# A change to a kernel

A Trainium2 kernel in Tile. Each change is traced through the code before it is run; then its result is given, and at the end why.

## The inputs

From the reference program:

~~~python
kernel_name = 'mk_decoder_preln_d1_seqx_r8_2adb53'
~~~

The reference program's inputs, by name, type and shape:

~~~text
x: float32 [32, 64, 512]
ctx_4096: float32 [32, 64, 512]
pos_BxS2: int32 [32, 64]
mask_BxSxS2_ik0: int32 [32, 64, 64]
L0_attn_in_proj_w: float32 [512, 2048]
L0_attn_conv_w: float32 [1024, 4]
L0_attn_conv_b: float32 [1024]
L0_attn_x_proj_w: float32 [64, 1024]
L0_attn_dt_proj_w: float32 [1024, 32]
L0_attn_dt_bias: float32 [1024]
L0_attn_A_log: float32 [1024, 16]
L0_attn_D_param: float32 [1024]
L0_attn_out_proj_w: float32 [512, 1024]
L0_attn_dt_ln_w: float32 [32]
L0_attn_B_ln_w: float32 [16]
L0_attn_C_ln_w: float32 [16]
L0_xattn_Wq: float32 [512, 4096]
L0_xattn_Wk: float32 [512, 1024]
L0_xattn_Wv: float32 [512, 1024]
L0_xattn_Wo: float32 [4096, 512]
L0_ffn_A_w: float32 [512, 512]
L0_ffn_B_w: float32 [512, 512]
L0_ffn_Wq_w: float32 [16, 512]
L0_ffn_keys: float32 [64, 16]
~~~

## The kernel

This version passes the check below. Parts that the changes do not touch are left out, as marked.

~~~python
import math
from contextlib import ExitStack
import concourse.bass as bass
import concourse.tile as tile
from concourse import mybir
from concourse.masks import make_identity
from concourse._compat import with_exitstack
F32 = mybir.dt.float32
F32R = mybir.dt.float32r
I32 = mybir.dt.int32
AF = mybir.ActivationFunctionType
ALU = mybir.AluOpType
AX = mybir.AxisListType
PSUM = bass.MemoryType.PSUM
DRAM = bass.MemoryType.DRAM
P = 128
NB = 32
S = 64
D = 512
T = NB * S
DIN = 1024
NST = 16
DTR = 32
KT = D // P
CH = DIN // P
HEADS = 32
KVH = 8
HD = 128
NEXP = 64
RANK = 8
LOGSET = "natural_log_exp_and_others"
GM = 256
NBM = GM // S
NTM = GM // P
NBLK = GM // 32
NE = 5
LAG = 2
LAG_O = 1
NSTK = 3
NSM = (0, 2)
NWO = 7
PRE = (0, 0, 2, 0)
POST = (1, 3, 2, 3)
NKV = (2, 2, 2, 2)
KVA = 5
LQ = 2
LO = 4
ORDER = 'S0 S1 Q Q T0 T1 Q O0 Q O1'
NWQ = 6
NSTG = 4
KVF = 1
GA = 512
NBA = GA // S
NTA = GA // P
# ... lines 55 to 80 left out
):
    nc = tc.nc
    PE, DVE, ACT, POOL, SP = nc.tensor, nc.vector, nc.scalar, nc.gpsimd, nc.sync
    dram = ctx.enter_context(tc.tile_pool(name="dram", bufs=1, space=DRAM))
    x1_d = dram.tile([T, D], F32, name="x1_d")
    k_d = dram.tile([KVH, HD, T], F32, name="k_d")
    v_d = dram.tile([T // P, P, KVH * HD], F32, name="v_d")
    hl_d = dram.tile([2 * HEADS + 2 * KT, P, 2, D], F32, name="hl_d")
    cs_d = dram.tile([2, P, T], F32, name="cs_d")
    kvw_d = dram.tile([2 * KVH, P, 2, KT, P], F32, name="kvw_d")
    const = ctx.enter_context(tc.tile_pool(name="const", bufs=1))
    ident = const.tile([P, P], F32, name="ident")
    make_identity(nc, ident)
    ACT.preload_act_table_set(LOGSET)
    def rsqrt_newton(pool, ms, n, tag):
        lg = pool.tile([P, n], F32, tag=tag + "_lg", name=tag + "_lg")
        ACT.activation(lg, ms, AF.Ln)
        r0 = pool.tile([P, n], F32, tag=tag + "_r0", name=tag + "_r0")
        ACT.activation(r0, lg, AF.Exp, scale=-0.5)
        t = pool.tile([P, n], F32, tag=tag + "_t", name=tag + "_t")
        DVE.tensor_tensor(t, r0, r0, ALU.mult)
        DVE.tensor_tensor(t, t, ms, ALU.mult)
        DVE.tensor_scalar(t, t, -0.5, 1.5, ALU.mult, ALU.add)
        r = pool.tile([P, n], F32, tag=tag + "_r", name=tag + "_r")
        DVE.tensor_tensor(r, r0, t, ALU.mult)
        return r
    def layernorm(pool, xts, tag):
        n = len(xts)
        mv = pool.tile([P, n, 2], F32, tag=tag + "_mv", name=tag + "_mv")
        for j, xt in enumerate(xts):
            st = pool.tile([P, 6], F32, tag=tag + "_st", name=tag + "_st")
            DVE.bn_stats(st, xt)
            DVE.bn_aggr(mv[:, j, :], st)
        var = pool.tile([P, n], F32, tag=tag + "_var", name=tag + "_var")
        DVE.tensor_scalar(var, mv[:, :, 1], 1e-5, None, ALU.add)
        rstd = rsqrt_newton(pool, var, n, tag)
        return mv, rstd
    def mamba():
        with ExitStack() as mctx:
            wp = mctx.enter_context(tc.tile_pool(name="m_w", bufs=1))
            p1 = mctx.enter_context(tc.tile_pool(name="m_p1", bufs=1))
            p2 = mctx.enter_context(tc.tile_pool(name="m_p2", bufs=2))
            ep = mctx.enter_context(tc.tile_pool(name="m_e", bufs=NE))
            ps_s = mctx.enter_context(tc.tile_pool(name="m_ps_s", bufs=2, space=PSUM))
            ps_m = mctx.enter_context(tc.tile_pool(name="m_ps_m", bufs=2, space=PSUM))
            ps_t = mctx.enter_context(tc.tile_pool(name="m_ps_t", bufs=1, space=PSUM))
            ps_d = mctx.enter_context(tc.tile_pool(name="m_ps_d", bufs=1, space=PSUM))
            nw = DTR + 2 * NST
            wx = wp.tile([P, CH, nw], F32, name="wx")
            SP.dma_start(wx, w_x)
            wdt = wp.tile([DTR + 1, DIN], F32, name="wdt")
            SP.dma_start(wdt, w_dt)
            cw = wp.tile([P, CH, 4], F32, name="cw")
            SP.dma_start(cw, conv_w)
            cb = wp.tile([P, CH], F32, name="cb")
            SP.dma_start(cb, conv_b)
            dp = wp.tile([P, CH], F32, name="dp")
            SP.dma_start(dp, d_par)
            lnw = wp.tile([P, nw], F32, name="lnw")
            SP.dma_start(lnw, ln_w.unsqueeze(0).broadcast_to([P, nw]))
            alog = wp.tile([P, CH * NST], F32, name="alog")
            SP.dma_start(alog, a_log)
            a_neg = wp.tile([P, CH * NST], F32, name="a_neg")
            ACT.activation(a_neg, alog, AF.Exp)
            DVE.tensor_scalar(a_neg, a_neg, -1.0, -1e-25, ALU.mult, ALU.min)
            identr = wp.tile([P, P], F32R, name="identr")
            ACT.activation(identr, ident, AF.Copy)
            sel = wp.tile([P, 4, 4, 32], F32, name="sel")
# ... lines 149 to 153 left out
            delta = wp.tile([P, 32], F32, name="delta")
# ... lines 155 to 157 left out
            hl = wp.tile([P, NBLK, 2, 2, 32], F32R, name="hl")
            POOL.memset(hl.bitcast(F32), 0.0)
            dtrT2 = []
            for i in range(2):
                t = wp.tile([DTR + 1, GM], F32, name=f"dtrT{i}")
                POOL.memset(t[DTR : DTR + 1, :], 1.0)
                dtrT2.append(t)
            class G:
                pass
            def front(g):
                v = G()
                v.g = g
                r0 = g * GM
                xts = []
                for j in range(NTM):
                    xt = p1.tile([P, D], F32, tag=f"xt{j}", name="xt", bufs=1)
                    SP.dma_start(xt, x[r0 + j * P : r0 + (j + 1) * P, :])
                    xts.append(xt)
                mv, rstd = layernorm(p2, xts, "mln")
                xnT = p2.tile([P, KT, GM], F32, tag="xnT", name="xnT", bufs=1)
                for j in range(NTM):
                    xn = p2.tile([P, D], F32, tag="ab", name="xn", bufs=1)
                    DVE.tensor_scalar(
                        xn, xts[j], mv[:, j, 0:1], rstd[:, j : j + 1], ALU.subtract, ALU.mult
                    )
                    pt = ps_t.tile([P, KT, P], F32, tag="pt", name="pt")
                    for k in range(KT):
                        PE.transpose(pt[:, k, :], xn[:, k * P : (k + 1) * P], ident)
                    ACT.activation(xnT[:, :, j * P : (j + 1) * P], pt, AF.Copy)
                yield v
                v.xc = p2.tile([P, CH, GM], F32, tag="xc", name="xc", bufs=2)
                for c2 in range(CH):
                    if c2 == CH // 2:
                        yield from dtbc(v)
                        v.zs = p2.tile([P, CH, GM], F32, tag="zs", name="zs", bufs=2)
                    pm = ps_m.tile([P, 2, NBM, S], F32, tag="pm", name="pm")
                    for h in range(2):
                        c = 2 * c2 + h
                        wi = p2.tile([P, KT, P], F32, tag="wi", name="wi", bufs=3)
                        SP.dma_start(wi, w_in[c])
                        for k in range(KT):
                            PE.matmul(
                                pm[:, h, :, :],
                                wi[:, k, :],
                                xnT[:, k, :],
                                start=(k == 0),
                                stop=(k == KT - 1),
# ... lines 205 to 237 left out
            def dtbc(v):
# ... lines 239 to 241 left out
                pp = ps_t.tile([P, NTM, nw], F32, tag="pt", name="pp")
# ... lines 243 to 251 left out
                ssm = p2.tile([P, NTM, nw], F32, tag="ssm", name="ssm")
                ACT.activation(ssm, pp, AF.Copy)
                sq = p2.tile([P, NTM, nw], F32, tag="sq", name="sq", bufs=1)
                DVE.tensor_tensor(sq, ssm, ssm, ALU.mult)
                ms = p2.tile([P, 3, NTM], F32, tag="ms", name="ms")
# ... lines 257 to 273 left out
                pd = ps_t.tile([DTR, NTM, P], F32, tag="pt", name="pd")
# ... lines 275 to 277 left out
                pc = ps_t.tile([NST, NTM, P], F32, tag="pt", name="pc")
                for j in range(NTM):
                    PE.transpose(pc[:, j, :], ssm[:, j, DTR + NST : nw], ident)
                cT = p2.tile([NST, GM], F32, tag="cT", name="cT", bufs=1)
                DVE.tensor_copy(cT, pc.rearrange("p a b -> p (a b)"))
                c_d = dram.tile([NBM, NST, S], F32, tag="c_d", name="c_d", bufs=2)
# ... lines 284 to 287 left out
                for b in range(NBM // 2):
                    cr = p2.tile([P, 2, NST, S], F32, tag="crep", name="crep", bufs=3)
# ... lines 290 to 293 left out
                pb = ps_t.tile([P, NTM, 4, NST], F32, tag="pt", name="pb")
# ... lines 295 to 303 left out
                bst = p2.tile([P, NBLK, NST], F32R, tag="bst", name="bst")
                pbv = pb.rearrange("p j q n -> p (j q) n")
                ACT.activation(bst, pbv, AF.Copy)
                DVE.tensor_tensor(
                    bst[64:128], pbv[64:128], bst[64:128].bitcast(F32), ALU.subtract
                )
                v.dgs = []
                for bk in range(NBLK):
                    dg = p2.tile([P, NST, 32], F32R, tag="dg", name="dg", bufs=12)
                    DVE.tensor_tensor(
                        dg,
                        bst[:, bk, :].bitcast(F32).unsqueeze(2).broadcast_to([P, NST, 32]),
                        delta.unsqueeze(1).broadcast_to([P, NST, 32]),
                        ALU.mult,
                    )
                    v.dgs.append(dg)
                yield v
            def prep(v, c2):
                pdt = ps_d.tile([P, 2, GM], F32, tag="pd", name="pdt")
# ... lines 323 to 331 left out
                ab = p2.tile([P, 2, GM], F32, tag="ab", name="ab", bufs=1)
                ACT.activation(ab, pdt, AF.Abs)
                ACT.activation(ab, ab, AF.Exp, scale=-1.0)
                w1 = p2.tile([P, 2, GM], F32, tag="w1", name="w1", bufs=1)
                ACT.activation(w1, ab, AF.Identity, bias=1.0)
                lg = p2.tile([P, 2, GM], F32, tag="lg", name="lg", bufs=1)
# ... lines 338 to 340 left out
                dt = p2.tile([P, 2, GM], F32, tag="dt", name="dt")
                DVE.scalar_tensor_tensor(dt, pdt, 0.0, lg, ALU.max, ALU.add)
                dtx = p2.tile([P, 2, GM], F32, tag="w1", name="dtx", bufs=1)
# ... lines 344 to 346 left out
                for h in range(2):
# ... lines 348 to 356 left out
                    st = p2.tile([P, NBLK, P], F32R, tag="st", name="st", bufs=NSTK)
                    for b4 in range(NBLK // 4):
                        pst = ps_d.tile([P, 4, P], F32R, tag="pd", name="pst")
# ... lines 360 to 367 left out
            def scan(v, c2, dt, sts):
                for h in range(2):
# ... lines 370 to 372 left out
                    for o in range(2):
                        e = ep.tile([P, NBM, 8, S], F32, tag="e", name="e")
# ... lines 375 to 382 left out
                        for b2 in range(NBM // 2):
                            pss = ps_s.tile([P, 2, 8, S], F32, tag="pss", name="pss")
# ... lines 385 to 419 left out
                    def fin(v=v, c=c, e0=es[0]):
                        ys = p2.tile([P, NBM, S], F32, tag="ys", name="ys")
                        ysf = ys.rearrange("p b t -> p (b t)")
                        if c % NSM[1] < NSM[0]:
                            py = ps_t.tile([P, NBM, S], F32, tag="pt", name="py")
# ... lines 425 to 441 left out
            def back(g, v):
                r0 = g * GM
                pos_ = [ps_m.tile([P, D], F32, tag="pm", name="po") for _ in range(NTM)]
                for c in range(CH):
                    wo = p2.tile([P, D], F32, tag="wo", name="wo", bufs=3)
# ... lines 447 to 455 left out
                for j in range(NTM):
                    xr = p2.tile([P, D], F32, tag="xr", name="xr", bufs=1)
                    SP.dma_start(xr, x[r0 + j * P : r0 + (j + 1) * P, :])
                    DVE.tensor_tensor(xr, pos_[j], xr, ALU.add)
                    SP.dma_start(x1_d[r0 + j * P : r0 + (j + 1) * P, :], xr)
            def kv_units(g):
                r0 = g * GM
                cx = p2.tile([P, 2, KT, GM], F32R, tag="cx", name="cx", bufs=1)
                for k2 in range(KT // 2):
                    stg = p2.tile([P, 2, GM], F32, tag="kvs", name="cstg", bufs=2)
                    SP.dma_start(
                        stg,
                        ctxT[k2 * 2 * P : (k2 + 1) * 2 * P, r0 : r0 + GM].rearrange(
                            "(k p) t -> p k t", p=P
                        ),
                    )
                    ks = slice(2 * k2, 2 * k2 + 2)
                    ACT.activation(cx[:, 0, ks, :], stg, AF.Copy)
                    DVE.tensor_tensor(
                        cx[:, 1, ks, :], stg, cx[:, 0, ks, :].bitcast(F32), ALU.subtract
                    )
                cs = p2.tile([P, NTM, 2, HD], F32, tag="kvs", name="cs", bufs=2)
                for j in range(NTM):
                    pi = p2.tile([P, 1], I32, tag="pi", name="pi")
                    SP.dma_start(pi, pos[r0 + j * P : r0 + (j + 1) * P].unsqueeze(1))
                    POOL.indirect_dma_start(
                        out=cs[:, j].rearrange("p a d -> p (a d)"),
                        out_offset=None,
                        in_=rope_tab,
                        in_offset=bass.IndirectOffsetOnAxis(ap=pi[:, 0:1], axis=0),
                    )
                pt = ps_m.tile([P, 2, NTM, P], F32, tag="pm", name="pcs")
                for j in range(NTM):
                    for i in range(2):
                        PE.transpose(pt[:, i, j, :], cs[:, j, i, :], ident)
                ct = p2.tile([P, 2, NTM * P], F32, tag="kvs", name="ct", bufs=2)
                ACT.activation(ct, pt.rearrange("p i j t -> p i (j t)"), AF.Copy)
                SP.dma_start(cs_d[:, :, r0 : r0 + GM].rearrange("i p t -> p i t"), ct)
                for u in range(KVH):
                    pm = ps_m.tile([P, 2, GM], F32, tag="pm", name="pkv")
                    for i in range(2):
                        w = p2.tile([P, 2, KT, P], F32R, tag="kvw", name="kvw", bufs=2)
                        if g == 0:
                            stg = p2.tile([P, KT, P], F32, tag="kvs", name="wstg", bufs=2)
                            SP.dma_start(stg, w_kv[2 * u + i])
                            ACT.activation(w[:, 0], stg, AF.Copy)
                            DVE.tensor_tensor(w[:, 1], stg, w[:, 0].bitcast(F32), ALU.subtract)
                            SP.dma_start(kvw_d[2 * u + i], w.bitcast(F32))
                        else:
                            SP.dma_start(w.bitcast(F32), kvw_d[2 * u + i])
                        if u < KVH // 2:
# ... lines 507 to 515 left out
                        else:
                            wv = w.rearrange("p a (k h) d -> p a k (h d)", h=2)
                            for j in range(NTM):
                                for k in range(2):
                                    for a, b in ((0, 0), (0, 1), (1, 0)):
                                        PE.matmul(
                                            pm[:, j, :],
                                            cx[:, a, 2 * i + k, j * P : (j + 1) * P],
                                            wv[:, b, k, :],
                                            start=(i + j + k + a + b == 0),
                                            stop=(i == 1 and j == 1 and k == 1 and a == 1),
                                        )
                    o = p2.tile([P, 2, GM], F32, tag="kvs", name="kvo", bufs=2)
                    ACT.activation(o, pm, AF.Copy)
                    if u < KVH // 2:
                        SP.dma_start(
                            k_d[2 * u : 2 * u + 2, :, r0 : r0 + GM].rearrange("h d t -> d h t"), o
                        )
                    else:
                        vs_ = slice((u - KVH // 2) * 2 * HD, (u - KVH // 2 + 1) * 2 * HD)
                        SP.dma_start(
                            v_d[g * NTM : (g + 1) * NTM, :, vs_].rearrange("j p d -> p j d"), o
                        )
                    yield
# ... lines 540 to 548 left out
            for k in range(ng * npair):
# ... lines 550 to 552 left out
                if g + 1 < ng:
                    for _ in range(PRE[c2]):
                        vs[g + 1] = next(gen)
                cur = nxt
                if k + 1 < ng * npair:
                    g1, c1 = divmod(k + 1, npair)
                    nxt = prep(vs[g1], c1)
                scan(vs[g], c2, *cur)
                if g + 1 < ng:
                    for _ in range(POST[c2]):
                        vs[g + 1] = next(gen)
                for _ in range(NKV[c2]):
                    next(kvg)
            while pend:
                pend.pop(0)()
    def attention():
        with ExitStack() as actx:
            wp = actx.enter_context(tc.tile_pool(name="a_w", bufs=1))
            p2 = actx.enter_context(tc.tile_pool(name="a_p2", bufs=2))
            ps_q = actx.enter_context(tc.tile_pool(name="a_ps_q", bufs=2, space=PSUM))
            ps_s = actx.enter_context(tc.tile_pool(name="a_ps_s", bufs=2, space=PSUM))
            ps_t = actx.enter_context(tc.tile_pool(name="a_ps_t", bufs=1, space=PSUM))
            ps_v = actx.enter_context(tc.tile_pool(name="a_ps_v", bufs=2, space=PSUM))
            ps_o = actx.enter_context(tc.tile_pool(name="a_ps_o", bufs=1, space=PSUM))
            WQ = SP
            fk = wp.tile([NST, NEXP], F32, name="fk")
            SP.dma_start(fk, f_k)
            neg = wp.tile([P, 1], F32, name="neg")
            DVE.memset(neg, -1e9 * math.sqrt(HD))
            SCALE = 1.0 / math.sqrt(HD)
            def load_w(g, j, src, tag, bufs):
                w = p2.tile([P, 2, D], F32R, tag=tag, name=tag, bufs=bufs)
                if g == 0:
                    stg = p2.tile([P, D], F32, tag="stg", name="stg", bufs=NSTG)
                    SP.dma_start(stg, src)
                    ACT.activation(w[:, 0], stg, AF.Copy)
                    POOL.tensor_tensor(w[:, 1], stg, w[:, 0].bitcast(F32), ALU.subtract)
                    WQ.dma_start(hl_d[j], w.bitcast(F32))
                else:
                    SP.dma_start(w.bitcast(F32), hl_d[j])
                return w[:, 0], w[:, 1]
            frs = wp.tile([P, KT, NST], F32, name="frs")
            SP.dma_start(frs, f_r)
            frh = wp.tile([P, KT, NST], F32R, name="frh")
            frl = wp.tile([P, KT, NST], F32R, name="frl")
            ACT.activation(frh, frs, AF.Copy)
            DVE.tensor_tensor(frl, frs, frh.bitcast(F32), ALU.subtract)
            def mm3(o, lh, ll, rh, rl, first, last):
                PE.matmul(o, lh, rh, start=first, stop=False)
                PE.matmul(o, lh, rl, start=False, stop=False)
                PE.matmul(o, ll, rh, start=False, stop=last)
            class G:
                pass
            def normed_T(v, tag):
                mv, rstd = layernorm(p2, v.accs, tag)
                hi = p2.tile([P, KT, GA], F32R, tag="xh", name="xh", bufs=2)
                lo = p2.tile([P, KT, GA], F32R, tag="xl", name="xl", bufs=2)
                for j in range(NTA):
                    xn = p2.tile([P, D], F32, tag="t1", name="xn", bufs=2)
                    DVE.tensor_scalar(
                        xn, v.accs[j], mv[:, j, 0:1], rstd[:, j : j + 1], ALU.subtract, ALU.mult
                    )
                    pt = ps_t.tile([P, KT, P], F32, tag="pt", name="pt")
                    for k in range(KT):
                        PE.transpose(pt[:, k, :], xn[:, k * P : (k + 1) * P], ident)
                    js = slice(j * P, (j + 1) * P)
                    ACT.activation(hi[:, :, js], pt, AF.Copy)
                    DVE.tensor_tensor(lo[:, :, js], pt, hi[:, :, js].bitcast(F32), ALU.subtract)
                return hi, lo
            def prelim(g):
                v = G()
                v.g = g
                r0 = g * GA
                b0 = g * NBA
                v.accs = []
                for j in range(NTA):
                    a = p2.tile([P, D], F32, tag=f"acc{j}", name="acc", bufs=2)
                    SP.dma_start(a, x1_d[r0 + j * P : r0 + (j + 1) * P, :])
                    v.accs.append(a)
                v.cosT = p2.tile([P, GA], F32, tag="cosT", name="cosT", bufs=2)
                v.sinT = p2.tile([P, GA], F32, tag="sinT", name="sinT", bufs=2)
                SP.dma_start(v.cosT, cs_d[0, :, r0 : r0 + GA])
                SP.dma_start(v.sinT, cs_d[1, :, r0 : r0 + GA])
                mk = p2.tile([P, NBA, S], I32, tag="mk", name="mk", bufs=1)
                for h in range(2):
                    SP.dma_start(mk[64 * h : 64 * h + 64], mask[:, b0 : b0 + NBA, :])
                v.mz = p2.tile([P, NBA, S], I32, tag="mz", name="mz", bufs=2)
                DVE.tensor_scalar(v.mz, mk, 0, None, ALU.is_equal)
                v.xh, v.xl = normed_T(v, "aln")
                return v
            def rope(v, pq, o):
                t1 = p2.tile([P, GA], F32, tag="t1", name="t1", bufs=2)
                DVE.tensor_tensor(t1, pq, v.cosT, ALU.mult)
                t2 = p2.tile([P, GA], F32, tag="t2", name="t2", bufs=2)
                DVE.tensor_tensor(t2[0:64], pq[64:128], v.sinT[64:128], ALU.mult)
                DVE.tensor_tensor(t2[64:128], pq[0:64], v.sinT[0:64], ALU.mult)
                POOL.tensor_tensor(
                    o,
                    t1.rearrange("p (b t) -> p b t", t=S),
                    t2.rearrange("p (b t) -> p b t", t=S),
                    ALU.add,
                )
            def proj(v, kv):
# ... lines 656 to 659 left out
                if kv % 2 == 0:
                    v.vt = p2.tile([P, NTA, 2 * HD], F32, tag="vt", name="vt")
# ... lines 662 to 669 left out
                pk = p2.tile([P, GA], F32, tag="kr", name="kr")
                SP.dma_start(pk, k_d[kv, :, tg : tg + GA])
                w.kT = p2.tile([P, NBA, S], F32, tag="kT", name="kT")
                rope(v, pk, w.kT)
                w.qT = p2.tile([P, NBA, 4, S], F32, tag="qT", name="qT", bufs=2)
                w.wos = []
                return w
            def load_q(j):
                if j < n * 4:
                    wqs.append(load_w(j // HEADS, j % HEADS, w_q[j % HEADS], "wq", NWQ))
            def load_o(j):
                if j < n * 4:
                    wos.append(load_w(j // HEADS, HEADS + j % HEADS, w_o[j % HEADS], "wo", NWO))
            def qhead(v, w, j):
                load_q(j + LQ)
                load_o(j + LO)
                qh, ql = wqs.pop(0)
                pq = ps_q.tile([P, GA], F32, tag="pq", name="pq")
                for k in range(KT):
                    mm3(pq, qh[:, k * HD : (k + 1) * HD], ql[:, k * HD : (k + 1) * HD], v.xh[:, k, :], v.xl[:, k, :], k == 0, k == KT - 1)
                rope(v, pq, w.qT[:, :, j % 4, :])
            def attn_s(v, w, u):
                pS = ps_s.tile([P, 2, 4, S], F32, tag="pS", name="pS")
# ... lines 693 to 709 left out
                mx = p2.tile([P, 8], F32, tag="mx", name="mx")
                DVE.tensor_reduce(mx, pS8, AX.X, ALU.max)
                e = p2.tile([P, 8, S], F32, tag="e", name="e", bufs=2)
# ... lines 713 to 716 left out
                sm = p2.tile([P, 8], F32, tag="sm", name="sm")
                DVE.tensor_reduce(sm, e, AX.X, ALU.add)
                DVE.reciprocal(sm, sm)
                en = p2.tile([P, 2, 4, S], F32, tag="en", name="en", bufs=2)
# ... lines 721 to 727 left out
            def attn_t(v, w, u):
                pT = ps_t.tile([P, 2, 2, P], F32, tag="pt", name="pT")
# ... lines 730 to 736 left out
                aT = p2.tile([P, 2, 2 * P], F32, tag="aT", name="aT", bufs=2)
                ACT.activation(aT, pT.rearrange("p a b t -> p a (b t)"), AF.Copy)
                xTh = p2.tile([P, 4, 4 * S], F32R, tag="xTh", name="xTh", bufs=2)
                xTl = p2.tile([P, 4, 4 * S], F32R, tag="xTl", name="xTl", bufs=2)
                for bb in range(2):
                    pv = ps_v.tile([P, 2, 4, S], F32, tag="pv", name="pav")
# ... lines 743 to 755 left out
            def attn_o(v, w, u):
# ... lines 757 to 760 left out
                for jj in range(2):
                    js = slice(jj * P, (jj + 1) * P)
                    po = ps_o.tile([P, D], F32, tag="po", name="po")
                    for h in range(4):
                        mm3(
                            po,
                            xTh[:, h, js],
                            xTl[:, h, js],
                            w.wos[h][0],
                            w.wos[h][1],
                            h == 0,
                            h == 3,
                        )
                    a = v.accs[2 * u + jj]
                    DVE.tensor_tensor(a, po, a, ALU.add)
            def ffn(v):
                r0 = v.g * GA
                xh, xl = normed_T(v, "fln")
                fas = [load_w(v.g, 2 * HEADS + k, f_a[k], "wq", NWQ) for k in range(KT)]
                pr_ = ps_q.tile([P, GA], F32, tag="pq", name="prq")
                for k in range(KT):
                    mm3(
                        pr_[0:NST, :],
                        frh[:, k, :],
                        frl[:, k, :],
                        xh[:, k, :],
                        xl[:, k, :],
# ... lines 788 to 790 left out
                rq = p2.tile([NST, GA], F32, tag="t2", name="rq", bufs=2)
                ACT.activation(rq, pr_[0:NST, :], AF.Copy)
                fbs = None
                for j in range(NTA):
                    js = slice(j * P, (j + 1) * P)
                    psc = ps_s.tile([P, NEXP], F32, tag="pS", name="psc")
                    PE.matmul(psc, rq[:, js], fk, start=True, stop=True)
                    sc = p2.tile([P, NEXP], F32, tag="sc", name="sc")
                    ACT.activation(sc, psc, AF.Copy)
                    m1 = p2.tile([P, 8], F32, tag="m1", name="m1")
                    DVE.max(m1, sc)
                    s2 = p2.tile([P, NEXP], F32, tag="s2", name="s2")
                    DVE.match_replace(s2, m1, sc, -3.0e38)
                    m2 = p2.tile([P, 8], F32, tag="m2", name="m2")
                    DVE.max(m2, s2)
                    DVE.match_replace(s2, m2, s2, -3.0e38)
                    DVE.tensor_scalar(s2, s2, -3.0e38, None, ALU.is_equal)
                    DVE.tensor_scalar(sc, sc, m1[:, 0:1], None, ALU.subtract)
                    ACT.activation(sc, sc, AF.Exp)
                    DVE.tensor_tensor(sc, sc, s2, ALU.mult)
                    gs = p2.tile([P, 1], F32, tag="gs", name="gs")
                    DVE.tensor_reduce(gs, sc, AX.X, ALU.add)
                    DVE.reciprocal(gs, gs)
                    DVE.tensor_scalar(sc, sc, gs, None, ALU.mult)
                    pz = ps_v.tile([P, D], F32, tag="pv", name="pz")
                    for k in range(KT):
                        mm3(pz, xh[:, k, js], xl[:, k, js], fas[k][0], fas[k][1], k == 0, k == KT - 1)
                    if fbs is None:
                        fbs = []
                        for k in range(KT):
                            fbs.append(
                                load_w(
                                    v.g, 2 * HEADS + KT + k, f_b[k], "xTh" if k % 2 else "xTl", 2
                                )
                            )
                    zg = p2.tile([P, NEXP, RANK], F32, tag="t1", name="zg", bufs=2)
                    DVE.tensor_tensor(
                        zg,
                        pz.rearrange("p (e r) -> p e r", r=RANK),
                        sc.unsqueeze(2).broadcast_to([P, NEXP, RANK]),
                        ALU.mult,
                    )
                    pt = ps_t.tile([P, KT, P], F32, tag="pt", name="ptz")
                    zf = zg.rearrange("p e r -> p (e r)")
                    for k in range(KT):
                        PE.transpose(pt[:, k, :], zf[:, k * P : (k + 1) * P], ident)
                    zh = p2.tile([P, KT, P], F32R, tag="en", name="zh", bufs=2)
                    zl = p2.tile([P, KT, P], F32R, tag="e", name="zl", bufs=2)
                    ACT.activation(zh, pt, AF.Copy)
                    DVE.tensor_tensor(zl, pt, zh.bitcast(F32), ALU.subtract)
                    po = ps_o.tile([P, D], F32, tag="po", name="pfo")
                    for k in range(KT):
                        mm3(po, zh[:, k, :], zl[:, k, :], fbs[k][0], fbs[k][1], k == 0, k == KT - 1)
                    DVE.scalar_tensor_tensor(v.accs[j], po, 2.0, v.accs[j], ALU.mult, ALU.add)
                    SP.dma_start(out[r0 + j * P : r0 + (j + 1) * P, :], v.accs[j])
            n = (T // GA) * KVH
            wqs, wos = [], []
            vs = {0: prelim(0)}
            for j in range(LQ):
                load_q(j)
            for j in range(LO):
                load_o(j)
            nxt = proj(vs[0], 0)
            for h in range(4):
                qhead(vs[0], nxt, h)
            for i in range(n):
# ... lines 857 to 861 left out
                if i + 1 < n:
                    g1, k1 = divmod(i + 1, KVH)
                    nxt = proj(vs[g1], k1)
                for op in ORDER.split():
                    if op == "Q":
                        if i + 1 < n:
                            qhead(vs[g1], nxt, h)
                            h += 1
                    else:
                        f = {"S": attn_s, "T": attn_t, "O": attn_o}[op[0]]
                        f(v, w, int(op[1]))
                if kv == KVF and g > 0:
                    ffn(vs[g - 1])
            ffn(vs[g])
    mamba()
    attention()
_OUT_SHAPE = (NB, S, D)
def _layout(np, i):
    def c(a):
        return np.ascontiguousarray(a)
    def slabs(w, n):
        k = w.shape[0] // P
        return c(w.reshape(k, P, -1, n).transpose(2, 1, 0, 3))
    def rows(w):
        return c(w.reshape(-1, P, w.shape[1]).transpose(1, 0, 2))
    def chan(v):
        return c(v.reshape(CH, P, -1).transpose(1, 0, 2).reshape(P, -1))
# ... lines 889 to 919 left out
    cs, sn = np.cos(fr).astype(np.float32), np.sin(fr).astype(np.float32)
    a["rope_tab"] = c(np.concatenate([cs, cs, sn, -sn], 1))
    return a
def kernel(**inputs):
# ... lines 924 to 929 left out
    for name, a in laid.items():
        arrays[f"in_{name}"] = a
        args.append(
            nc.dram_tensor(
# ... lines 934 to 936 left out
    args.append(nc.dram_tensor("out_0", (T, D), F32, kind="ExternalOutput").ap())
# ... lines 938 to 942 left out
~~~

## The check

Each version is built for the chip and then run in the instruction-level simulator with its race detector on. The run must end, and the outputs must be finite and agree with the reference within bounds. A version can fail by a data race, a semaphore race, a deadlock, NaN or inf, wrong values, a read of memory that it has not written, or a refusal by the build. The simulator fills memory that was never written with NaN and refuses most reads of bytes that still belong to an earlier tile. Tile gives a tile its slot at its first write; tiles of one tag take their slots in the order in which the code first writes them, while other ready work may be reordered; a deadlock over slots is found when the kernel is built. The race detector takes semaphore waits and drains, with what follows from them, as order. Queue order serves between TensorE's matmuls and transposes, except in the row-tile case below; on another engine it does not order a compute instruction's write after an earlier compute instruction's read, whatever the distance. It also counts as data races, when nothing orders them, two engines on one PSUM bank and 32-partition quadrant, reads included; two matmuls from different row tiles of one tiling mode into one bank and quadrant; and two Pool instructions in which different Q7 cores both read or both write the same 16 partitions, the cores being counted from each operand's start partition. A wait on an engine's compute instruction covers its earlier compute instructions. Most reads of SBUF or PSUM bytes last written under another tensor's name are refused, padding included.

## Change 1, to the kernel above

~~~diff
--- before.py
+++ after.py
@@ -42,6 +42,7 @@
 PRE = (0, 0, 2, 0)
 POST = (1, 3, 2, 3)
 NKV = (2, 2, 2, 2)
+NKVE = (3, 3, 2, 0)
 KVA = 5
 LQ = 2
 LO = 4
@@ -117,14 +118,15 @@
         return mv, rstd
     def mamba():
         with ExitStack() as mctx:
+            mf = mctx.enter_context(tc.tile_pool(name="m_f", bufs=1))
+            mg = mctx.enter_context(tc.tile_pool(name="m_g", bufs=1))
             wp = mctx.enter_context(tc.tile_pool(name="m_w", bufs=1))
-            p1 = mctx.enter_context(tc.tile_pool(name="m_p1", bufs=1))
             p2 = mctx.enter_context(tc.tile_pool(name="m_p2", bufs=2))
             ep = mctx.enter_context(tc.tile_pool(name="m_e", bufs=NE))
-            ps_s = mctx.enter_context(tc.tile_pool(name="m_ps_s", bufs=2, space=PSUM))
-            ps_m = mctx.enter_context(tc.tile_pool(name="m_ps_m", bufs=2, space=PSUM))
             ps_t = mctx.enter_context(tc.tile_pool(name="m_ps_t", bufs=1, space=PSUM))
             ps_d = mctx.enter_context(tc.tile_pool(name="m_ps_d", bufs=1, space=PSUM))
+            ps_m = mctx.enter_context(tc.tile_pool(name="m_ps_m", bufs=2, space=PSUM))
+            ps_s = mctx.enter_context(tc.tile_pool(name="m_ps_s", bufs=2, space=PSUM))
             nw = DTR + 2 * NST
             wx = wp.tile([P, CH, nw], F32, name="wx")
             SP.dma_start(wx, w_x)
@@ -170,11 +172,11 @@
                 r0 = g * GM
                 xts = []
                 for j in range(NTM):
-                    xt = p1.tile([P, D], F32, tag=f"xt{j}", name="xt", bufs=1)
+                    xt = mf.tile([P, D], F32, tag=f"xt{j}", name="xt", bufs=1)
                     SP.dma_start(xt, x[r0 + j * P : r0 + (j + 1) * P, :])
                     xts.append(xt)
                 mv, rstd = layernorm(p2, xts, "mln")
-                xnT = p2.tile([P, KT, GM], F32, tag="xnT", name="xnT", bufs=1)
+                xnT = mf.tile([P, KT, GM], F32, tag="xnT", name="xnT", bufs=1)
                 for j in range(NTM):
                     xn = p2.tile([P, D], F32, tag="ab", name="xn", bufs=1)
                     DVE.tensor_scalar(
@@ -193,7 +195,7 @@
                     pm = ps_m.tile([P, 2, NBM, S], F32, tag="pm", name="pm")
                     for h in range(2):
                         c = 2 * c2 + h
-                        wi = p2.tile([P, KT, P], F32, tag="wi", name="wi", bufs=3)
+                        wi = mf.tile([P, KT, P], F32, tag="wi", name="wi", bufs=3)
                         SP.dma_start(wi, w_in[c])
                         for k in range(KT):
                             PE.matmul(
@@ -309,7 +311,7 @@
                 )
                 v.dgs = []
                 for bk in range(NBLK):
-                    dg = p2.tile([P, NST, 32], F32R, tag="dg", name="dg", bufs=12)
+                    dg = mg.tile([P, NST, 32], F32R, tag="dg", name="dg", bufs=12)
                     DVE.tensor_tensor(
                         dg,
                         bst[:, bk, :].bitcast(F32).unsqueeze(2).broadcast_to([P, NST, 32]),
@@ -460,9 +462,9 @@
                     SP.dma_start(x1_d[r0 + j * P : r0 + (j + 1) * P, :], xr)
             def kv_units(g):
                 r0 = g * GM
-                cx = p2.tile([P, 2, KT, GM], F32R, tag="cx", name="cx", bufs=1)
+                cx = mf.tile([P, 2, KT, GM], F32R, tag="cx", name="cx", bufs=1)
                 for k2 in range(KT // 2):
-                    stg = p2.tile([P, 2, GM], F32, tag="kvs", name="cstg", bufs=2)
+                    stg = mf.tile([P, 2, GM], F32, tag="kvs", name="cstg", bufs=2)
                     SP.dma_start(
                         stg,
                         ctxT[k2 * 2 * P : (k2 + 1) * 2 * P, r0 : r0 + GM].rearrange(
@@ -474,7 +476,7 @@
                     DVE.tensor_tensor(
                         cx[:, 1, ks, :], stg, cx[:, 0, ks, :].bitcast(F32), ALU.subtract
                     )
-                cs = p2.tile([P, NTM, 2, HD], F32, tag="kvs", name="cs", bufs=2)
+                cs = mf.tile([P, NTM, 2, HD], F32, tag="kvs", name="cs", bufs=2)
                 for j in range(NTM):
                     pi = p2.tile([P, 1], I32, tag="pi", name="pi")
                     SP.dma_start(pi, pos[r0 + j * P : r0 + (j + 1) * P].unsqueeze(1))
@@ -488,15 +490,15 @@
                 for j in range(NTM):
                     for i in range(2):
                         PE.transpose(pt[:, i, j, :], cs[:, j, i, :], ident)
-                ct = p2.tile([P, 2, NTM * P], F32, tag="kvs", name="ct", bufs=2)
+                ct = mf.tile([P, 2, NTM * P], F32, tag="kvs", name="ct", bufs=2)
                 ACT.activation(ct, pt.rearrange("p i j t -> p i (j t)"), AF.Copy)
                 SP.dma_start(cs_d[:, :, r0 : r0 + GM].rearrange("i p t -> p i t"), ct)
                 for u in range(KVH):
                     pm = ps_m.tile([P, 2, GM], F32, tag="pm", name="pkv")
                     for i in range(2):
-                        w = p2.tile([P, 2, KT, P], F32R, tag="kvw", name="kvw", bufs=2)
+                        w = mf.tile([P, 2, KT, P], F32R, tag="kvw", name="kvw", bufs=2)
                         if g == 0:
-                            stg = p2.tile([P, KT, P], F32, tag="kvs", name="wstg", bufs=2)
+                            stg = mf.tile([P, KT, P], F32, tag="kvs", name="wstg", bufs=2)
                             SP.dma_start(stg, w_kv[2 * u + i])
                             ACT.activation(w[:, 0], stg, AF.Copy)
                             DVE.tensor_tensor(w[:, 1], stg, w[:, 0].bitcast(F32), ALU.subtract)
@@ -525,7 +527,7 @@
                                             start=(i + j + k + a + b == 0),
                                             stop=(i == 1 and j == 1 and k == 1 and a == 1),
                                         )
-                    o = p2.tile([P, 2, GM], F32, tag="kvs", name="kvo", bufs=2)
+                    o = mf.tile([P, 2, GM], F32, tag="kvs", name="kvo", bufs=2)
                     ACT.activation(o, pm, AF.Copy)
                     if u < KVH // 2:
                         SP.dma_start(
@@ -561,17 +563,18 @@
                 if g + 1 < ng:
                     for _ in range(POST[c2]):
                         vs[g + 1] = next(gen)
-                for _ in range(NKV[c2]):
+                for _ in range((NKV if g + 1 < ng else NKVE)[c2]):
                     next(kvg)
             while pend:
                 pend.pop(0)()
     def attention():
         with ExitStack() as actx:
+            af = actx.enter_context(tc.tile_pool(name="a_f", bufs=2))
             wp = actx.enter_context(tc.tile_pool(name="a_w", bufs=1))
             p2 = actx.enter_context(tc.tile_pool(name="a_p2", bufs=2))
+            ps_t = actx.enter_context(tc.tile_pool(name="a_ps_t", bufs=1, space=PSUM))
             ps_q = actx.enter_context(tc.tile_pool(name="a_ps_q", bufs=2, space=PSUM))
             ps_s = actx.enter_context(tc.tile_pool(name="a_ps_s", bufs=2, space=PSUM))
-            ps_t = actx.enter_context(tc.tile_pool(name="a_ps_t", bufs=1, space=PSUM))
             ps_v = actx.enter_context(tc.tile_pool(name="a_ps_v", bufs=2, space=PSUM))
             ps_o = actx.enter_context(tc.tile_pool(name="a_ps_o", bufs=1, space=PSUM))
             WQ = SP
@@ -603,21 +606,22 @@
                 PE.matmul(o, ll, rh, start=False, stop=last)
             class G:
                 pass
-            def normed_T(v, tag):
-                mv, rstd = layernorm(p2, v.accs, tag)
-                hi = p2.tile([P, KT, GA], F32R, tag="xh", name="xh", bufs=2)
-                lo = p2.tile([P, KT, GA], F32R, tag="xl", name="xl", bufs=2)
-                for j in range(NTA):
-                    xn = p2.tile([P, D], F32, tag="t1", name="xn", bufs=2)
+            def normed_T(accs, hi, lo, j0, tag):
+                mv, rstd = layernorm(p2, accs, tag)
+                for j in range(len(accs)):
+                    xn = af.tile([P, D], F32, tag="t1", name="xn", bufs=2)
                     DVE.tensor_scalar(
-                        xn, v.accs[j], mv[:, j, 0:1], rstd[:, j : j + 1], ALU.subtract, ALU.mult
+                        xn, accs[j], mv[:, j, 0:1], rstd[:, j : j + 1], ALU.subtract, ALU.mult
                     )
                     pt = ps_t.tile([P, KT, P], F32, tag="pt", name="pt")
                     for k in range(KT):
                         PE.transpose(pt[:, k, :], xn[:, k * P : (k + 1) * P], ident)
-                    js = slice(j * P, (j + 1) * P)
+                    js = slice((j0 + j) * P, (j0 + j + 1) * P)
                     ACT.activation(hi[:, :, js], pt, AF.Copy)
                     DVE.tensor_tensor(lo[:, :, js], pt, hi[:, :, js].bitcast(F32), ALU.subtract)
+            def new_x():
+                hi = af.tile([P, KT, GA], F32R, tag="xh", name="xh", bufs=2)
+                lo = af.tile([P, KT, GA], F32R, tag="xl", name="xl", bufs=2)
                 return hi, lo
             def prelim(g):
                 v = G()
@@ -626,7 +630,7 @@
                 b0 = g * NBA
                 v.accs = []
                 for j in range(NTA):
-                    a = p2.tile([P, D], F32, tag=f"acc{j}", name="acc", bufs=2)
+                    a = af.tile([P, D], F32, tag=f"acc{j}", name="acc", bufs=2)
                     SP.dma_start(a, x1_d[r0 + j * P : r0 + (j + 1) * P, :])
                     v.accs.append(a)
                 v.cosT = p2.tile([P, GA], F32, tag="cosT", name="cosT", bufs=2)
@@ -638,10 +642,11 @@
                     SP.dma_start(mk[64 * h : 64 * h + 64], mask[:, b0 : b0 + NBA, :])
                 v.mz = p2.tile([P, NBA, S], I32, tag="mz", name="mz", bufs=2)
                 DVE.tensor_scalar(v.mz, mk, 0, None, ALU.is_equal)
-                v.xh, v.xl = normed_T(v, "aln")
+                v.xh, v.xl = new_x()
+                normed_T(v.accs, v.xh, v.xl, 0, "aln")
                 return v
             def rope(v, pq, o):
-                t1 = p2.tile([P, GA], F32, tag="t1", name="t1", bufs=2)
+                t1 = af.tile([P, GA], F32, tag="t1", name="t1", bufs=2)
                 DVE.tensor_tensor(t1, pq, v.cosT, ALU.mult)
                 t2 = p2.tile([P, GA], F32, tag="t2", name="t2", bufs=2)
                 DVE.tensor_tensor(t2[0:64], pq[64:128], v.sinT[64:128], ALU.mult)
@@ -773,28 +778,38 @@
                         )
                     a = v.accs[2 * u + jj]
                     DVE.tensor_tensor(a, po, a, ALU.add)
-            def ffn(v):
+            def ffn(v, u):
                 r0 = v.g * GA
-                xh, xl = normed_T(v, "fln")
-                fas = [load_w(v.g, 2 * HEADS + k, f_a[k], "wq", NWQ) for k in range(KT)]
-                pr_ = ps_q.tile([P, GA], F32, tag="pq", name="prq")
+                nj = NTA // 2
+                if u == 0:
+                    v.fx = new_x()
+                xh, xl = v.fx
+                normed_T(v.accs[u * nj : (u + 1) * nj], xh, xl, u * nj, "fln")
+                if u == 0:
+                    v.fas = [load_w(v.g, 2 * HEADS + k, f_a[k], "wq", NWQ) for k in range(KT)]
+                    v.fbs = [
+                        load_w(v.g, 2 * HEADS + KT + k, f_b[k], "xTh" if k % 2 else "xTl", 2)
+                        for k in range(KT)
+                    ]
+                fas, fbs = v.fas, v.fbs
+                us = slice(u * nj * P, (u + 1) * nj * P)
+                pr_ = ps_q.tile([P, nj * P], F32, tag="pq", name="prq")
                 for k in range(KT):
                     mm3(
                         pr_[0:NST, :],
                         frh[:, k, :],
                         frl[:, k, :],
-                        xh[:, k, :],
-                        xl[:, k, :],
+                        xh[:, k, us],
+                        xl[:, k, us],
                         k == 0,
                         k == KT - 1,
                     )
-                rq = p2.tile([NST, GA], F32, tag="t2", name="rq", bufs=2)
+                rq = p2.tile([NST, nj * P], F32, tag="t2", name="rq", bufs=2)
                 ACT.activation(rq, pr_[0:NST, :], AF.Copy)
-                fbs = None
-                for j in range(NTA):
-                    js = slice(j * P, (j + 1) * P)
+                scs = []
+                for j in range(nj):
                     psc = ps_s.tile([P, NEXP], F32, tag="pS", name="psc")
-                    PE.matmul(psc, rq[:, js], fk, start=True, stop=True)
+                    PE.matmul(psc, rq[:, j * P : (j + 1) * P], fk, start=True, stop=True)
                     sc = p2.tile([P, NEXP], F32, tag="sc", name="sc")
                     ACT.activation(sc, psc, AF.Copy)
                     m1 = p2.tile([P, 8], F32, tag="m1", name="m1")
@@ -812,28 +827,25 @@
                     DVE.tensor_reduce(gs, sc, AX.X, ALU.add)
                     DVE.reciprocal(gs, gs)
                     DVE.tensor_scalar(sc, sc, gs, None, ALU.mult)
+                    scs.append(sc)
+                zgs = []
+                for j in range(nj):
+                    js = slice((u * nj + j) * P, (u * nj + j + 1) * P)
                     pz = ps_v.tile([P, D], F32, tag="pv", name="pz")
                     for k in range(KT):
                         mm3(pz, xh[:, k, js], xl[:, k, js], fas[k][0], fas[k][1], k == 0, k == KT - 1)
-                    if fbs is None:
-                        fbs = []
-                        for k in range(KT):
-                            fbs.append(
-                                load_w(
-                                    v.g, 2 * HEADS + KT + k, f_b[k], "xTh" if k % 2 else "xTl", 2
-                                )
-                            )
-                    zg = p2.tile([P, NEXP, RANK], F32, tag="t1", name="zg", bufs=2)
+                    zg = af.tile([P, NEXP, RANK], F32, tag="t1", name="zg", bufs=2)
                     DVE.tensor_tensor(
                         zg,
                         pz.rearrange("p (e r) -> p e r", r=RANK),
-                        sc.unsqueeze(2).broadcast_to([P, NEXP, RANK]),
+                        scs[j].unsqueeze(2).broadcast_to([P, NEXP, RANK]),
                         ALU.mult,
                     )
+                    zgs.append(zg.rearrange("p e r -> p (e r)"))
+                for j in range(nj):
                     pt = ps_t.tile([P, KT, P], F32, tag="pt", name="ptz")
-                    zf = zg.rearrange("p e r -> p (e r)")
                     for k in range(KT):
-                        PE.transpose(pt[:, k, :], zf[:, k * P : (k + 1) * P], ident)
+                        PE.transpose(pt[:, k, :], zgs[j][:, k * P : (k + 1) * P], ident)
                     zh = p2.tile([P, KT, P], F32R, tag="en", name="zh", bufs=2)
                     zl = p2.tile([P, KT, P], F32R, tag="e", name="zl", bufs=2)
                     ACT.activation(zh, pt, AF.Copy)
@@ -841,8 +853,9 @@
                     po = ps_o.tile([P, D], F32, tag="po", name="pfo")
                     for k in range(KT):
                         mm3(po, zh[:, k, :], zl[:, k, :], fbs[k][0], fbs[k][1], k == 0, k == KT - 1)
-                    DVE.scalar_tensor_tensor(v.accs[j], po, 2.0, v.accs[j], ALU.mult, ALU.add)
-                    SP.dma_start(out[r0 + j * P : r0 + (j + 1) * P, :], v.accs[j])
+                    a = v.accs[u * nj + j]
+                    DVE.scalar_tensor_tensor(a, po, 2.0, a, ALU.mult, ALU.add)
+                    SP.dma_start(out[r0 + (u * nj + j) * P : r0 + (u * nj + j + 1) * P, :], a)
             n = (T // GA) * KVH
             wqs, wos = [], []
             vs = {0: prelim(0)}
@@ -870,9 +883,11 @@
                     else:
                         f = {"S": attn_s, "T": attn_t, "O": attn_o}[op[0]]
                         f(v, w, int(op[1]))
+                        if i + 1 == n and op[0] == "O":
+                            ffn(v, int(op[1]))
                 if kv == KVF and g > 0:
-                    ffn(vs[g - 1])
-            ffn(vs[g])
+                    ffn(vs[g - 1], 0)
+                    ffn(vs[g - 1], 1)
     mamba()
     attention()
 _OUT_SHAPE = (NB, S, D)
~~~

### Trace

1. The diff, hunk by hunk.
- Constants: `NKVE = (3, 3, 2, 0)` is added.
- mamba pools: `mf` and `mg` are opened first, `p1` goes away, and the PSUM pools are reordered.
- front: `xt`, `xnT` and `wi` move to `mf`. dtbc: `dg` moves to `mg`.
- kv_units: `cx`, `kvw` and all printed `kvs` tiles move to `mf`.
- The mamba loop takes its kv counts from `NKVE` in the last group.
- attention pools: `af` is new and `ps_t` is opened first.
- `normed_T` now fills given tiles from block `j0`. `new_x` allocates `xh`/`xl` in `af`. `acc`, `t1` and `zg` also move to `af`.
- ffn is split into halves `u`, with the `fbs` loads early and separate loops for scores, pz/zg and output.
- The main loop calls `ffn(v, int(op[1]))` after each O of the last iteration. The middle groups call both halves after the ORDER loop.

2. Moved mamba tiles. Does a tag end up split between pools so that a slot is short? The `kvs` writers are cstg, cs, ct, wstg and kvo, and all five now come from `mf` with bufs=2. `kvw` keeps 2, `wi` 3, `dg` 12, and `xt{j}`, `xnT` and `cx` 1 each. The counts and shapes are those of the removed lines, so the mamba bytes are unchanged.

3. PSUM banks in mamba. ps_t 1 + ps_d 1 + ps_m 2 slots of [P,2,256] F32 = 2 KiB each make 4 banks. `pss` is [P,2,8,64] F32 = 4 KiB = 2 banks, times 2 = 4. The total is 8 both before and after; only the addresses change. In attention: 1 + 2 + 2 + 2 + 1 = 8 banks.

4. The kv counts. Each `kv_units` yields once per u, 8 times. `NKV` sums to 8 and `NKVE` sums to 3+3+2+0 = 8, so the last group still draws 8 units. The construction of `kvg` is left out, but the total number of `next` calls does not change. Taking the last group's units earlier only asks for inputs and `kvw_d` slabs stored at g == 0.

5. Indices of the half ffn. GA = 512, NTA = 4, nj = 2. For u = 0, `normed_T(accs[0:2], ..., 0)` fills columns 0..255 and `us` is 0..255. For u = 1, j0 = 2 fills 256..511, and `us` is 256..511. `pr_` is [P,256], with start at k = 0 and stop at k = 3. `rq` is [16,256] and is read at j*128, inside its width. `js` for pz is (2u+j)*128, matching what the same half wrote. No unwritten column is read. The output rows and accs use 2u+j as well.

6. Tiles held over the new loops. `scs` holds 2 `sc` tiles and `p2` has bufs=2 by default. `zgs` holds 2 `zg` tiles in `t1` with bufs=2; the half's xn tiles come first and are released by their transposes. Two `pz` fit in ps_v's 2 slots. So j = 0 and j = 1 both fit, and the second half begins after their last readers in code order.

7. `wq` slots, NWQ = 6. At a middle ffn, two prefetched query weights (LQ = 2) sit in `wqs` and `fas` takes 4, making 6. `v.fas` stays until u = 1 of the same call pair, with no qhead between, so no load stands in the way. In the last iteration i = 31, `i + 1 < n` is false, n*4 = 128 bounds load_q, and all 128 heads have been popped. `fas` then finds room.

8. `xh`/`xl` slots, 2 each. At the middle call the current group's v.xh and the previous group's v.fx are live. In the last iteration the query heads are all done, so v.xh has had its last reader and v.fx(3) can be placed. This closes on `if i + 1 < n: qhead(...)`.

9. `fbs` slots, middle call. The four tiles are [P,2,512] F32R = 4096 B; k = 0, 2 take tag `xTl` and k = 1, 3 take `xTh`, 2 slots each. The call stands after the whole ORDER loop, so T0, T1, O0 and O1 of that iteration precede it. Both old `xTl` tiles have their readers earlier in code, and both slots come free. The next iteration's T0 follows the last reader of fbs. Fine.

10. `fbs` slots, last iteration, i = 31. ORDER without the Qs runs S0, S1, T0, T1, O0, ffn(v,0), O1, ffn(v,1). T0 takes `xTl` slot A and `xTh` slot A; T1 takes slots B. O0 reads the first pair in `mm3(po, xTh[:, h, js], xTl[:, h, js], ...)`, after which slots A are free. Slots B wait for O1. The lines that hand `xTh`/`xTl` to attn_o are left out, yet attn_o(1) adds to `v.accs[2 * u + jj]`, accs[2] and accs[3], so it must consume the tiles T1 made; js covers the 256 columns of one u.

11. Loads in ffn(v,0): fbs[0] goes to `xTl` A and fbs[1] to `xTh` A. fbs[2] needs a second `xTl` slot. One is held by T1's tile until O1's matmuls, the other by fbs[0], which is read up to the last ffn half. So fbs[2] waits for O1, which stands later in code. Could the scheduler simply pull O1 forward as other ready work?

12. O1 writes `po = ps_o.tile(..., tag="po")`, and ps_o has bufs=1. ffn(v,0) writes two tiles of the same tag, `pfo` for j = 0 and j = 1, before O1's in code. Tiles of one tag get their first writes in code order, so O1's `po` must follow both. `pfo` of j = 0 may start with fbs[0] and fbs[1], but its k = 2 step reads `fbs[2][0]`, and its release needs the `DVE.scalar_tensor_tensor(a, po, 2.0, a, ...)` after k = 3. Hence fbs[2] waits for the T1 `xTl` tile, that tile for O1's matmuls, those for the `po` slot, and the slot for pfo, which waits for fbs[2]. The cycle is closed, and reordering of other work cannot open it. `xTh` with fbs[3] makes the same cycle.

13. Does the group number change this? At g = 3, load_w takes its else branch, `SP.dma_start(w.bitcast(F32), hl_d[j])`, which is still the first write of a tile under tag `xTl`. No path avoids the slot.

14. Weighing. The moved pools, kv counts, banks, indices and held sc/zg tiles close by count. The early fbs loads between O0 and O1 of the last iteration form a wait cycle over `xTl`/`xTh` (2 slots) and `po` (1 slot) on every schedule. Slot cycles are found at build time, so the forecast is that the build stops with a deadlock before any value is computed.

Verdict before the run: it deadlocks (chance of passing: 4 in 100).

### Result

The version deadlocked.

~~~text
DeadlockException: Deadlock detected!
Tile xTl_19073 (needed by I-19074, InstDMACopy from kernel.py::595) is waiting for a slot of tag 'xTl' (without tag= or offset=, a tile's tag is its name) of pool 'a_p2' (bufs=2); all of that tag's slots are held by xTl_18983, xTl_19069.
Tile xTh_19075 (needed by I-19076, InstDMACopy from kernel.py::595) is waiting for a slot of tag 'xTh' (without tag= or offset=, a tile's tag is its name) of pool 'a_p2' (bufs=2); all of that tag's slots are held by xTh_18982, xTh_19071.
Tile pfo_19193 (needed by I-19194, InstMatmult from kernel.py::604) is waiting for a slot of tag 'po' of pool 'a_ps_o' (bufs=1); all of that tag's slots are held by pfo_19169.
If the tiles on a line above must be live at the same time, raise bufs= for their tag or give some of them another tag.
  line 953, in kernel: with tile.TileContext(nc) as tc:
~~~

## Trying a fix

Step 12 found it: `xTl_19073` and `xTh_19075` are `fbs[2]` and `fbs[3]`, kept out by T1's `xTl_18983` and `xTh_18982` beside `fbs[0]`, `fbs[1]` (`xTl_19069`, `xTh_19071`); `pfo_19169` holds `po`. The last group needs two other slots; `wq` has them.

~~~diff
--- before.py
+++ after.py
@@ -788,8 +788,10 @@
                 if u == 0:
                     v.fas = [load_w(v.g, 2 * HEADS + k, f_a[k], "wq", NWQ) for k in range(KT)]
-                    v.fbs = [
-                        load_w(v.g, 2 * HEADS + KT + k, f_b[k], "xTh" if k % 2 else "xTl", 2)
-                        for k in range(KT)
-                    ]
+                    v.fbs = []
+                    for k in range(KT):
+                        tg, nb = ("xTh" if k % 2 else "xTl"), 2
+                        if v.g == T // GA - 1 and k >= 2:
+                            tg, nb = "wq", NWQ
+                        v.fbs.append(load_w(v.g, 2 * HEADS + KT + k, f_b[k], tg, nb))
                 fas, fbs = v.fas, v.fbs
                 us = slice(u * nj * P, (u + 1) * nj * P)
~~~

In the last group `fbs[0]` and `fbs[1]` need only the slots that O0 frees. All 128 query weights are spent by then, so four `fas` and two `fbs` fill exactly the six `wq` slots, with no later request. Earlier groups keep their tags, shapes match, and no space is added. The main risk is a value or race fault that the deadlock hid in the split or moved pools. Chance of passing: 87 in 100.

The patched version passed the check.

The pass confirms that the cycle is gone and that the split ffn, `NKVE` and the pool moves stand together; no hunk was tested alone, and the patched version was not run on a chip. The patch cures the fault for the check. It gives up no part of the change: the other groups keep their tags, and `ffn(v, 0)` still stands between O0 and O1. That the query weights are spent rests partly on left-out loop lines.

## Why change 1 failed

Tile's rule, as the check states it, decides the case: tiles of one tag get their first writes in code order, so O1's `po` cannot overtake the two `pfo` tiles that the code writes before it. In the earlier kernel the same tags were safe because `ffn(vs[g])` ran after the loop, with O1 ahead of it.

On a chip. The build stops while the instructions are being ordered, so no program exists and nothing reaches a chip.

The trace in hindsight. The forecast was right that the build stops with a deadlock. Step 12 decided it: it joined the 2-slot `xTl`/`xTh` tags to the 1-slot `po` tag, and the message shows a wait on each of these three tags, the one on `po` being that of the second `pfo`. The counts recompute: 4096 bytes for an `fbs` tile, also 4·256·4 for `xTl`, n = 4·8 = 32, 128 query heads, and 3+3+2+0 = 8 units. Step 10 inferred from `v.accs[2 * u + jj]`, with the left-out `attn_o` lines unseen, that O1 consumes T1's tiles; the two old holders in the message fit that. Steps 2 and 4 leaned on partly printed `kv_units` and mamba loop lines. The patched version keeps the pool moves, `NKVE` and the split ffn, so its pass settles the doubts of steps 2 to 9 for this check.

To carry over. When a consumer block is moved ahead of a later stage in the same iteration, list for each tag they share which tiles that stage still holds and which slots it still needs. If the block waits for a slot that only the stage's end frees, and the stage cannot end before the block gives up a slot or makes its own first writes of a shared tag, and that release or those first writes themselves depend on the slot the block waits for, the cycle is closed, in SBUF and PSUM alike.
